# A change to a kernel

A Trainium2 kernel in raw Bass. Each change is traced through the code before it is run; then its result is given, and at the end why.

## The inputs

From the reference program:

~~~python
kernel_name = 'mk_flamingo_gated_d2_seqx_r4_0aa5ad'
~~~

The reference program's inputs, by name, type and shape:

~~~text
x: float32 [16, 128, 256]
ctx_1024: float32 [16, 128, 256]
mask_BxS2_bf0: bool [16, 128]
mask_BxSxS2_ik0: int32 [16, 128, 128]
g_xattn: float32 [2]
g_ffn: float32 [2]
L0_xattn_Wq: float32 [256, 256]
L0_xattn_bq: float32 [256]
L0_xattn_Wk: float32 [256, 256]
L0_xattn_bk: float32 [256]
L0_xattn_Wv: float32 [256, 256]
L0_xattn_bv: float32 [256]
L0_ffn_router_w1: float32 [256, 128]
L0_ffn_router_w2: float32 [128, 16]
L0_ffn_w1: float32 [16, 256, 512]
L0_ffn_w2: float32 [16, 256, 512]
L0_ffn_w3: float32 [16, 512, 256]
L1_xattn_w_q: float32 [256, 256]
L1_xattn_w_k: float32 [256, 256]
L1_xattn_w_v: float32 [256, 256]
L1_xattn_w_o: float32 [256, 256]
L1_xattn_b_o: float32 [256]
L1_ffn_router_w: float32 [256, 32]
L1_ffn_w_gate: float32 [32, 256, 192]
L1_ffn_w_up: float32 [32, 256, 192]
L1_ffn_w_down: float32 [32, 192, 256]
L1_ffn_sh_gate: float32 [256, 512]
L1_ffn_sh_up: float32 [256, 512]
L1_ffn_sh_down: float32 [512, 256]
L1_ffn_sh_gate_w: float32 [256, 1]
~~~

## The kernel

This version passes the check below. Parts that the changes do not touch are left out, as marked.

~~~python
import concourse.bass as bass
from concourse import mybir
from contextlib import ExitStack
ACT = mybir.ActivationFunctionType
ALU = mybir.AluOpType
AX_X = mybir.AxisListType.X
F32 = mybir.dt.float32
BF16 = mybir.dt.bfloat16
F32R = mybir.dt.float32r
I32 = mybir.dt.int32
U8 = mybir.dt.uint8
U32 = mybir.dt.uint32
B, S, D = 16, 128, 256
# ... lines 14 to 26 left out
class Resident:
    def __init__(self, nc, ctx):
        def sb(name, shape, dt=F32):
            return ctx.enter_context(nc.sbuf_tensor(name, shape, dt))
# ... lines 31 to 43 left out
        self.banks = [ctx.enter_context(nc.psum_tensor(f"bank{i}", [128, 512], F32)) for i in range(8)]
# ... lines 45 to 78 left out
def attention0_phase(nc, r, a, rows, shares, w_raw, raw_in, xtok, xn_dram, x_dram):
# ... lines 80 to 85 left out
    NJ, NG, HP = STRIPS, HS, 32
    S_BANKS, PT_BANKS, OT = r.banks[0:4], r.banks[4:6], r.banks[7]
    KV, LOW, HIGH = r.banks[6], r.banks[6][:, 0:D], r.banks[6][:, D:2 * D]
# ... lines 89 to 91 left out
    UNIT_BANKS = (r.banks[0], r.banks[1], r.banks[2], r.banks[3], r.banks[6], r.banks[5])
# ... lines 93 to 96 left out
    with ExitStack() as ctx:
        def sb(name, shape, dt=F32):
            return ctx.enter_context(nc.sbuf_tensor("b0_" + name, shape, dt))
        def sem(name):
            return ctx.enter_context(nc.semaphore("b0_" + name))
# ... lines 102 to 117 left out
        P = [sb(f"P{n}", [128, NJ, NG, S]) for n in range(2)]
# ... lines 119 to 129 left out
        hid = P[0][:, :, :, :].rearrange("p j g s -> p (j g s)")
# ... lines 131 to 143 left out
        XK, HID, LOGITS = (r.banks[0:2], r.banks[2:4]), (r.banks[6], r.banks[5]), (r.banks[7], r.banks[4])
        TURNED = r.banks[0:2]
# ... lines 146 to 225 left out
        def _(pool):
# ... lines 227 to 300 left out
            for q in range(B // 4):
                gather_token(nc, r, xtok, rows, xn_dram, 0, q)
        @block.tensor
        def _(pe):
# ... lines 305 to 329 left out
            def scores(b):
# ... lines 331 to 338 left out
                for g in range(NG):
                    for j in range(NJ):
                        rows = slice(HP * j, HP * (j + 1))
                        last = nc.tensor.matmul(S_BANKS[j][:, g * S:(g + 1) * S], qT[b % 2][rows, g, :],
                                                kT[b % 2][rows, g, :], start=False, stop=g == NG - 1)
# ... lines 344 to 394 left out
            def logits(g):
# ... lines 396 to 398 left out
                for n in range(NB):
                    b = g * NB + n
                    at_col = PAD - (b % HB) * E0
                    last = nc.tensor.matmul(LOGITS[b // HB][:, 0:S], w2[:, at_col:at_col + 128], hid[:, b * S:(b + 1) * S],
# ... lines 403 to 405 left out
            def next_layer(u):
                if u >= 6:
                    pe.wait_ge(unit_sb, u - 3)
                if u < NKEYS:
                    g, half = u // 2, u % 2
                    for k in range(KD):
                        last = nc.tensor.matmul(unit_bank(u)[:, :].rearrange("p (b s) -> p b s", b=CG),
                                                wk1[:, k, half * 128:(half + 1) * 128], cT[:, g * CG:(g + 1) * CG, k, :],
# ... lines 414 to 472 left out
        def _(act):
# ... lines 474 to 484 left out
            def take_p(b, j):
# ... lines 486 to 488 left out
                nc.scalar.copy(pT[j % 2][:, :, :].rearrange("p g s -> p (g s)"), pt_bank(b, j + 1)[:, :]).then_inc(pt_sb, 1)
            def take_sums(b):
# ... lines 491 to 493 left out
                nc.scalar.copy(osT[:, :, :].rearrange("p j s -> p (j s)"), OT[:, :]).then_inc(osT_sb, 1)
# ... lines 495 to 500 left out
            for whole, parts in ((wkv, wkv_parts), (wq, wq_parts)):
                nc.scalar.copy(parts[0][:, :, :], whole[:, :, :]).then_inc(w_hi, 1)
# ... lines 503 to 507 left out
            def take_group(g):
                act.wait_ge(xt_ps, g + 1)
                nc.scalar.copy(rT[:, 1, g * NB * S:(g + 1) * NB * S], XK[g % 2][1][:, :]).then_inc(xt1_sb, 1)
            def silu(g):
                act.wait_ge(h_ps, g + 1)
                nc.scalar.activation(hid[:, g * NB * S:(g + 1) * NB * S], HID[g % 2][:, :], ACT.Silu).then_inc(h_sb, 1)
            def take_unit(u):
                act.wait_ge(unit_ps, u + 1)
                if u < NKEYS:
                    g, half = u // 2, u % 2
                    nc.scalar.copy(r.kT[:, half, g * CG:(g + 1) * CG, :].rearrange("p b s -> p (b s)"), unit_bank(u)[:, :]
                                   ).then_inc(unit_sb, 1)
                else:
# ... lines 521 to 523 left out
                    nc.scalar.copy(r.V[:, n:n + 2, :].rearrange("p b d -> p (b d)"), unit_bank(u)[:, :]).then_inc(unit_sb, 1)
# ... lines 525 to 570 left out
        def _(dve):
# ... lines 572 to 750 left out
            nc.vector.scalar_tensor_tensor(out=rows[:, :, :].rearrange("p e j -> p j e"),
# ... lines 752 to 768 left out
class Attention1Inputs:
# ... lines 770 to 772 left out
    def __init__(self, nc, ctx):
        def sb(name, shape, dt=F32):
            return ctx.enter_context(nc.sbuf_tensor("b1_" + name, shape, dt))
# ... lines 776 to 799 left out
def attention1_phase(nc, r, a, early, w_raw, shared_in, x_dram, wgu, wgu_in):
    NJ, NG, NC, HP = STRIPS, 4, early.NC, 32
    S_BANKS, PT_BANKS, OT = r.banks[0:4], r.banks[4:6], r.banks[7]
    LOW, HIGH = r.banks[6][:, 0:D], r.banks[6][:, D:2 * D]
# ... lines 804 to 815 left out
    with ExitStack() as ctx:
        def sb(name, shape, dt=F32):
            return ctx.enter_context(nc.sbuf_tensor("b1_" + name, shape, dt))
        def sem(name):
            return ctx.enter_context(nc.semaphore("b1_" + name))
# ... lines 821 to 829 left out
        P = [late[:, n * NJ * NG * S:(n + 1) * NJ * NG * S].rearrange("p (j g s) -> p j g s", j=NJ, g=NG) for n in range(2)]
# ... lines 831 to 901 left out
        def _(pe):
            def next_values(u):
                for n in range(2):
                    b = 2 * u + n
                    for k in range(KD):
                        first = (b % 4 * KD + k) * S
                        last = nc.tensor.matmul(r.banks[u][:, n * D:(n + 1) * D], w_raw[b // 4][:, first:first + S], wv[:, k, :],
                                                start=k == 0, stop=k == KD - 1)
                last.then_inc(unit_ps, 1)
            def turn_rows(t):
                rows = []
                if t + 3 < B:
# ... lines 914 to 916 left out
                    rows.append((LOW, xb[(t + 3) % 2][:, :]))
                if t >= 1:
# ... lines 919 to 921 left out
                    rows.append((HIGH, osb[(t - 1) % 2][:, :, :].rearrange("p h e -> p (h e)")))
                for out, x in rows:
# ... lines 924 to 926 left out
            def queries_and_output(t):
                pe.wait_ge(turned_sb, t + 3)
                if t + 2 < B:
                    for half in range(2):
                        for k in range(KD):
                            last = nc.tensor.matmul(LOW[:, half * S:(half + 1) * S], wq[:, k, half * 128:(half + 1) * 128],
# ... lines 933 to 947 left out
            def scores(b):
                pe.wait_ge(q_sb, b + 1)
                for g in range(NG):
                    for j in range(NJ):
                        rows = slice(HP * j, HP * (j + 1))
                        last = nc.tensor.matmul(S_BANKS[j][:, g * S:(g + 1) * S], qz[b % 2][rows, g % 2, g // 2, :],
                                                r.kT[rows, g // 2, ORDER[b], :], start=False, stop=g == NG - 1)
# ... lines 955 to 1024 left out
        def _(act):
# ... lines 1026 to 1031 left out
            def take_p(b, j):
# ... lines 1033 to 1035 left out
                nc.scalar.copy(pT[j % 2][:, :, :].rearrange("p g s -> p (g s)"), pt_bank(b, TURN_USE[j])[:, :]).then_inc(pt_sb, 1)
# ... lines 1037 to 1039 left out
            def take_values(u):
                act.wait_ge(unit_ps, u + 1)
                n = EARLY_V + 2 * u
                nc.scalar.copy(r.V[:, n:n + 2, :].rearrange("p b d -> p (b d)"), r.banks[u][:, :]).then_inc(unit_sb, 1)
# ... lines 1044 to 1065 left out
        def _(dve):
# ... lines 1067 to 1074 left out
            def take_turned(t):
                dve.wait_ge(turned_ps, t + 4)
                part = slice(0 if t + 3 < B else 1, 2 if t >= 1 else 1)
                nc.vector.tensor_copy(turned[t % 2][:, part, :, :].rearrange("p o k s -> p (o k s)"),
                                      r.banks[6][:, part.start * D:part.stop * D]).then_inc(turned_sb, 1)
# ... lines 1080 to 1166 left out
def gather_token(nc, r, xtok, rows, xn_dram, e, q):
    nc.gpsimd.indirect_dma_start(
        out=xtok[q][:, :], out_offset=None, in_=xn_dram[:, :],
        in_offset=bass.IndirectOffsetOnAxis(ap=rows[:, e, q:q + 1], axis=0)).then_inc(r.tok_in[q // 4], 16)
def experts0_phase(nc, r, a, rows, shares, w_raw, raw_in, xtok, xn_dram, x_dram, early):
    NH, NQ, NF = 2, 8, 2 * KF0
    SLOTS = 4 * 128
# ... lines 1174 to 1176 left out
    with ExitStack() as ctx:
        def sb(name, shape, dt=F32):
            return ctx.enter_context(nc.sbuf_tensor("e0_" + name, shape, dt))
        def sem(name):
            return ctx.enter_context(nc.semaphore("e0_" + name))
# ... lines 1182 to 1186 left out
        hid = [sb(f"hid{n}", [128, SLOTS]) for n in range(2)]
# ... lines 1188 to 1194 left out
        XK, G_BANK, U_BANK, EO = r.banks[0:2], r.banks[2:4], r.banks[4:6], r.banks[6:8]
# ... lines 1196 to 1209 left out
        def _(pool):
            def gather(e, h):
                pool.wait_ge(xt_ps, (e - 1) * NH + h + 1)
                for q in range(h * 4, h * 4 + 4):
                    gather_token(nc, r, xtok, rows, xn_dram, e, q)
            def scatter(e, q):
# ... lines 1216 to 1218 left out
                nc.gpsimd.indirect_dma_start(
                    out=x_dram[:, :], out_offset=bass.IndirectOffsetOnAxis(ap=rows[:, e, q:q + 1], axis=0),
                    in_=y[q][:, :], in_offset=None, compute_op=ALU.add).then_inc(added[q // 4], 16)
            for q in range(4, NQ):
                gather_token(nc, r, xtok, rows, xn_dram, 0, q)
# ... lines 1224 to 1230 left out
        def _(pe):
# ... lines 1232 to 1254 left out
            def down(e, v, q):
                h, p = q // 4, q % 4
                if p == 0:
                    pe.wait_ge(hidden_sb, e * NF + (h + 1) * KF0)
                pe.wait_ge(y_sb, e * NQ + q - 1 + A_Y)
                hi, lo = w_parts[v][2]
                terms = [(x, w, f) for x, w in ((hidden[0], hi), (hidden[1], hi), (hidden[0], lo)) for f in range(KF0)]
                for x, w, f in terms:
                    last = nc.tensor.matmul(EO[q % 2][:, 0:D], x[:, h * KF0 + f, p * 128:(p + 1) * 128],
                                            w[:, f * D:(f + 1) * D],
                                            start=(x, w, f) == terms[0], stop=(x, w, f) == terms[-1])
                last.then_inc(eo_ps, 1)
            def turn(i, first_turn, last_turn):
                for v in range(2):
# ... lines 1269 to 1273 left out
                    for q in range(NQ):
                        if more and q in TURN_AT:
                            turn_over(e + 1, TURN_AT.index(q))
                        down(e, v, q)
# ... lines 1278 to 1283 left out
        def _(act):
            for s, ahead in ((sg_sb, A_SG), (hid_sb, A_HID), (y_sb, A_Y), (xg_sb, A_XG), (eo_ps, A_EO)):
                act.sem_inc(s, ahead)
            def split_weights(e, v, n, more=True):
# ... lines 1288 to 1290 left out
                nc.scalar.copy(w_parts[v][n][0][:, :], w_raw[n][:, :]).then_inc(w_hi, 1)
            def split_tokens(e, v, h):
                act.wait_ge(xt_ps, e * NH + h + 1)
                for k in range(KD):
                    nc.scalar.copy(xg[v][0][:, k, h * SLOTS:(h + 1) * SLOTS], XK[k][:, :]).then_inc(xg_hi, 1)
            def turn(i, first_turn, last_turn):
                for v in range(2):
                    e = i * 2 + v
                    more = not (last_turn and v == 1)
                    for f in range(NF):
# ... lines 1301 to 1304 left out
                        nc.scalar.copy(hidden[0][:, f, :], hid[f % 2][:, :]).then_inc(hi_sb, 1)
# ... lines 1306 to 1327 left out
        def _(dve):
# ... lines 1329 to 1338 left out
            def turn(i, first_turn, last_turn):
                for v in range(2):
                    e = i * 2 + v
                    more = not (last_turn and v == 1)
                    for f in range(NF):
# ... lines 1344 to 1348 left out
                        nc.vector.tensor_tensor(hid[f % 2][:, :], sg[f % 2][:, :], U_BANK[f % 2][:, :], ALU.mult
                                                ).then_inc(hid_sb, 1)
                        dve.wait_ge(hi_sb, n + 1)
                        nc.vector.tensor_tensor(hidden[1][:, f, :], hid[f % 2][:, :], hidden[0][:, f, :].bitcast(F32),
# ... lines 1353 to 1366 left out
FT = F1 // 3
KFS = FS // 128
TT, PT = 64, 128
PAIRS = -(-(B * S * TOPK + E1 * (TT - 1)) // PT)
def routing1_phase(nc, r, a, pair, w_raw, spare, shared_in, wgu, wgu_in, w4, tile_expert, tile_rows, tile_dest, xn_dram, xt, x_in):
# ... lines 1372 to 1374 left out
    with ExitStack() as ctx:
        def sb(name, shape, dt=F32):
            return ctx.enter_context(nc.sbuf_tensor("d1_" + name, shape, dt))
        def sem(name):
            return ctx.enter_context(nc.semaphore("d1_" + name))
# ... lines 1380 to 1383 left out
        wd = w_raw[2][:, :].rearrange("p (k n) -> p k n", k=KFS)
# ... lines 1385 to 1391 left out
        TILE_WORDS = UNITS * 2 * PAIRS
        table_bf = sb("table", [128, 12 * B * E1], BF16)
        ex, expert, member, totals, mine, before = (
            table_bf[:, 2 * n * B * E1:2 * (n + 1) * B * E1].bitcast(F32).rearrange("p (b e) -> p b e", b=B) for n in range(6))
# ... lines 1396 to 1407 left out
        earlier = sb("earlier", [128, 128], BF16)
# ... lines 1409 to 1422 left out
        places = sb("places", [128, PT])
        tiles = sb("tiles", [128, PAIRS])
# ... lines 1425 to 1428 left out
        same_tile = table_bf[:, NMAP * TILE_WORDS:NMAP * TILE_WORDS + UNITS * PAIRS].rearrange("p (u n) -> p u n", u=UNITS)
        found, empty = (upto[:, :, :].rearrange("p b e -> p (b e)")[:, n * PAIRS:(n + 1) * PAIRS] for n in range(2))
        clipped = sb("clipped", [128, PAIRS], I32)
# ... lines 1432 to 1434 left out
        (wr_in, xb_sb, xt_ps, xt0_sb, xt1_sb, l_ps, made, max_sb, ex_sb, sig_sb, mem_sb, cnt_ps, te_sb, te_ps,
         place_sb, tile_sb, map_ps, g_ps, sg_sb, u_ps, us_sb, hid_sb, y_ps, y_sb, rows_sb, chain) = (sem(n) for n in (
             "wr_in", "xb_sb", "xt_ps", "xt0_sb", "xt1_sb", "l_ps", "made", "max_sb", "ex_sb", "sig_sb",
             "mem_sb", "cnt_ps", "te_sb", "te_ps", "place_sb", "tile_sb", "map_ps", "g_ps", "sg_sb", "u_ps", "us_sb", "hid_sb", "y_ps",
# ... lines 1439 to 1441 left out
        XK, LOG = (r.banks[0:2], r.banks[2:4]), r.banks[4:8]
        G_BANK, U_BANK, Y = r.banks[0:2], r.banks[2:4], r.banks[6:8]
        BEFORE, TOTALS = r.banks[4], r.banks[5]
        MAP, TE = r.banks[4], r.banks[5]
# ... lines 1446 to 1458 left out
        def _(pool):
# ... lines 1460 to 1464 left out
            iota(places[:, :], [[1, PT]])
            iota(tiles[:, :], [[1, PAIRS]])
# ... lines 1467 to 1504 left out
        def _(pe):
# ... lines 1506 to 1532 left out
            def down(i, between=None):
                pe.wait_ge(hid_sb, (i + 1) * KFS)
                for n in range(NB):
                    if i > 0 and n % 2 == 0:
                        pe.wait_ge(y_sb, (i - 1) * NB + n + 2)
                    for f in range(KFS):
                        last = nc.tensor.matmul(Y[n // 2][:, n % 2 * D:(n % 2 + 1) * D], hidden[i % 2][:, f, n * S:(n + 1) * S], wd[:, f, :],
                                                start=f == 0, stop=f == KFS - 1)
                    last.then_inc(y_ps, 1)
                    if between is not None:
                        between(n)
            def find(n):
# ... lines 1545 to 1549 left out
                for u in range(UNITS):
                    last = nc.tensor.matmul(MAP[:, 0:2 * PAIRS], at_place[n % NMAP][:, u, :],
# ... lines 1552 to 1584 left out
            down(0)
            up(2, name_experts)
            down(1, lambda n: find(2 + n // 2) if n % 2 == 1 else None)
            up(3, lambda f: find(4 + f))
            down(2)
            down(3)
        @block.scalar
        def _(act):
            for t in range(NT):
                act.wait_ge(xt_ps, t + 1)
                nc.scalar.copy(xT[:, 1, t * NB * S:(t + 1) * NB * S], XK[t % 2][1][:, :]).then_inc(xt1_sb, 1)
# ... lines 1596 to 1598 left out
            for m in range(NT * KFS):
# ... lines 1600 to 1604 left out
                nc.scalar.copy(us[m % 2][:, :], U_BANK[m % 2][:, :]).then_inc(us_sb, 1)
        @block.vector
        def _(dve):
# ... lines 1608 to 1611 left out
            def added(i):
                for n in range(NB):
                    b = i * NB + n
                    if n % 2 == 0:
                        dve.wait_ge(y_ps, b + 2)
                    nc.vector.scalar_tensor_tensor(out=r.X[:, b, :], in0=Y[n // 2][:, n % 2 * D:(n % 2 + 1) * D],
                                                   scalar=sig[:, b:b + 1], in1=r.X[:, b, :], op0=ALU.mult, op1=ALU.add
                                                   ).then_inc(y_sb, 1)
            def gated(i, first, end):
                for f in range(first, end):
                    m = i * KFS + f
                    dve.wait_ge(us_sb, m + 1)
                    if f == 0:
                        dve.wait_ge(hid_sb, i * KFS)
                        dve.wait_ge(y_ps, (i - 1) * NB)
                    nc.vector.tensor_tensor(hidden[i % 2][:, f, :], sg[f % 2][:, :], us[f % 2][:, :], ALU.mult
                                            ).then_inc(hid_sb, 1)
            def mark_tile(n):
# ... lines 1630 to 1634 left out
                ch.link(nc.vector.tensor_tensor(
                    same_tile, tiles[:, :].rearrange("p (o n) -> p o n", o=1).broadcast_to((128, UNITS, PAIRS)),
                    tile_of[:, :, :].rearrange("p b (k o) -> p (b k) o", o=1)[:, part, :].broadcast_to((128, UNITS, PAIRS)), ALU.is_equal))
                nc.vector.tensor_tensor(
                    at_tile[n % NMAP], same_tile.rearrange("p u (o n) -> p u o n", o=1).broadcast_to((128, UNITS, 2, PAIRS)),
                    value[:, part, :].rearrange("p u (v o) -> p u v o", o=1).broadcast_to((128, UNITS, 2, PAIRS)), ALU.mult
                    ).then_inc(tile_sb, 1)
                if n % 2 == 0:
                    nc.vector.tensor_tensor(
                        at_place[n % NMAP], places[:, :].rearrange("p (o n) -> p o n", o=1).broadcast_to((128, UNITS, PT)),
                        place_of[:, :, :].rearrange("p b (k o) -> p (b k) o", o=1)[:, part, :].broadcast_to((128, UNITS, PT)), ALU.is_equal
# ... lines 1646 to 1664 left out
            nc.vector.tensor_tensor(ex[:, :, :], logits, along(negmax[:, :], E1), ALU.add).then_inc(max_sb, 1)
            dve.wait_ge(ex_sb, 1)
            ch.link(nc.vector.tensor_reduce(sums[:, :], ex[:, :, :], AX_X, ALU.add))
            ch.link(nc.vector.reciprocal(rs[:, :], sums[:, :]))
            nc.vector.tensor_scalar(ez1[:, :], ez[:, :], 1.0, None, ALU.add)
            ch.link(nc.vector.tensor_tensor(ex[:, :, :], ex[:, :, :], along(rs[:, :], E1), ALU.mult))
            ch.link(nc.vector.reciprocal(sig[:, :], ez1[:, :]))
            nc.vector.tensor_scalar(sig[:, :], sig[:, :], r.gates[:, 3:4], None, ALU.mult)
            for b in range(B):
                last = nc.vector.max(top[:, b, :], ex[:, b, :])
            ch.link(last)
            for b in range(B):
                last = nc.vector.max_index(top_at[:, b, :], top[:, b, :], ex[:, b, :])
            ch.link(last)
            nc.vector.tensor_reduce(s4[:, :], top[:, :, 0:TOPK], AX_X, ALU.add)
            ch.link(nc.vector.tensor_copy(at[:, :, :], top_at[:, :, 0:TOPK]))
            nc.vector.reciprocal(i4[:, :], s4[:, :])
            for k in range(TOPK):
                last = nc.vector.tensor_tensor(choice[k][:, :, :], expert[:, :, :],
                                               at[:, :, k:k + 1].broadcast_to((128, B, E1)), ALU.is_equal)
            ch.link(last)
            ch.link(nc.vector.tensor_tensor(member[:, :, :], choice[0][:, :, :], choice[1][:, :, :], ALU.add))
            ch.link(nc.vector.tensor_tensor(member[:, :, :], member[:, :, :], choice[2][:, :, :], ALU.add))
            nc.vector.tensor_tensor(member_bf[:, :].rearrange("p (b e) -> p b e", b=B), member[:, :, :], choice[3][:, :, :], ALU.add
                                    ).then_inc(mem_sb, 1)
            ch.link(nc.vector.tensor_scalar(i4[:, :], i4[:, :], r.gates[:, 3:4], None, ALU.mult))
            nc.vector.tensor_tensor(w4[:, :, :], top[:, :, 0:TOPK], along(i4[:, :], TOPK), ALU.mult)
            ch.link(nc.vector.tensor_copy(upto[:, 0, :], zeros[:, :]))
            dve.wait_ge(cnt_ps, 1)
            nc.vector.tensor_copy(before[:, :, :].rearrange("p b e -> p (b e)"), BEFORE[:, :])
            ch.link(nc.vector.tensor_copy(totals[:, :, :].rearrange("p b e -> p (b e)"), TOTALS[:, :]))
            for b in range(B):
                ch.link(nc.vector.tensor_tensor(upto[:, b + 1, :], upto[:, b, :], totals[:, b, :], ALU.add))
            ch.link(nc.vector.tensor_scalar(whole[:, :], upto[:, B, :], float(TT - 1), None, ALU.add))
            ch.link(nc.vector.tensor_scalar(tiled[:, :], whole[:, :], TT.bit_length() - 1, None, ALU.logical_shift_right))
            ch.link(nc.vector.tensor_copy(ntiles[:, :], tiled[:, :]))
            ch.link(nc.vector.tensor_tensor_scan(ends[:, :], ntiles[:, :], zeros[:, :], 0.0, ALU.add, ALU.add))
            for u in range(2):
                last = nc.vector.tensor_scalar(done[:, u, :], ends[:, :], tile_at[:, u:u + 1], None, ALU.is_le)
            ch.link(last)
            ch.link(nc.vector.tensor_reduce(te[:, :], done[:, :, :], AX_X, ALU.add))
            nc.vector.tensor_scalar(te[:, :], te[:, :], float(E1 - 1), None, ALU.min).then_inc(te_sb, 1)
            ch.link(nc.vector.tensor_tensor(first[:, :], ends[:, :], ntiles[:, :], ALU.subtract))
            ch.link(nc.vector.tensor_scalar(first[:, :], first[:, :], float(TT), None, ALU.mult))
            ch.link(nc.vector.tensor_tensor(before[:, :, :], before[:, :, :], upto[:, 0:B, :], ALU.add))
            ch.link(nc.vector.tensor_tensor(before[:, :, :], before[:, :, :],
                                            first[:, :].rearrange("p (o e) -> p o e", o=1).broadcast_to((128, B, E1)), ALU.add))
            for k in range(TOPK):
                ch.link(nc.vector.tensor_tensor(mine[:, :, :], choice[k][:, :, :], before[:, :, :], ALU.mult))
                ch.link(nc.vector.tensor_reduce(slotf[:, :, k], mine[:, :, :], AX_X, ALU.add))
            ch.link(nc.vector.tensor_copy(slot[:, :, :], slotf[:, :, :]))
            nc.vector.tensor_scalar(parts[0][:, :, :], slot[:, :, :], PT.bit_length() - 1, None, ALU.logical_shift_right)
            ch.link(nc.vector.tensor_scalar(parts[1][:, :, :], slot[:, :, :], PT - 1, None, ALU.bitwise_and))
            nc.vector.tensor_copy(tile_of[:, :, :], parts[0][:, :, :])
            nc.vector.tensor_copy(place_of[:, :, :], parts[1][:, :, :]).then_inc(parts_sb, 1)
            added(0)
            dve.wait_ge(parts_sb, 1)
            for n in range(2):
                mark_tile(n)
            dve.wait_ge(te_ps, 1)
            nc.vector.tensor_copy(tile_expert[:, :, :], TE[0:1, 0:256].rearrange("p (u n) -> p u n", u=2)[:, :, 0:PAIRS])
            mark_tile(2)
            gated(2, 0, 2)
            mark_tile(3)
            mark_tile(4)
            gated(2, 2, KFS)
            mark_tile(5)
            mark_tile(6)
            added(1)
            mark_tile(7)
            gated(3, 0, 3)
            dve.wait_ge(map_ps, ROUNDS)
            nc.vector.tensor_scalar(empty, MAP[:, PAIRS:2 * PAIRS], 0.0, 2.0 ** 20, ALU.is_equal, ALU.mult)
            ch.link(nc.vector.tensor_scalar(found, MAP[:, 0:PAIRS], float(TOPK * B), -1.0, ALU.mult, ALU.add))
            ch.link(nc.vector.tensor_tensor(found, found, MAP[:, PAIRS:2 * PAIRS], ALU.add))
            ch.link(nc.vector.tensor_tensor(tile_dest[:, :], found, empty, ALU.add))
            ch.link(nc.vector.tensor_scalar(clipped[:, :], tile_dest[:, :], TOPK.bit_length() - 1, B * S - 1,
                                            ALU.logical_shift_right, ALU.bitwise_and))
            nc.vector.tensor_copy(tile_rows[:, :], clipped[:, :]).then_inc(rows_sb, 1)
            gated(3, 3, KFS)
# ... lines 1745 to 1751 stand in the diff
        def sb(name, shape, dt=F32):
            return ctx.enter_context(nc.sbuf_tensor("e1_" + name, shape, dt))
        def sem(name):
            return ctx.enter_context(nc.semaphore("e1_" + name))
        wt = [[w_raw[v][:, 0:KD * 2 * F1], sb(f"wt{v}_1", [128, KD * 2 * F1])] for v in range(NBUF)]
        NY = 4
        picked = [spare[:, :, :].rearrange("p (u k) d -> p u k d", u=2)]
        idle = [r.kT[:, :, :, :].rearrange("p o b s -> p (o b s)"), r.V[:, :, :].rearrange("p b d -> p (b d)")]
        whole = 2 * TOPK * D
# ... lines 1761 to 1771 stand in the diff
        xt_ps, xt_sb, wt0_sb, wt1_sb, gu_ps, sg_sb, hid_sb, ht_ps, ht_sb, y_ps, y_sb = (sem(n) for n in (
            "xt_ps", "xt_sb", "wt0_sb", "wt1_sb", "gu_ps", "sg_sb", "hid_sb", "ht_ps", "ht_sb", "y_ps", "y_sb"))
        diag = [sb(f"diag{n}", [128, TOPK, 128]) for n in range(2)]
# ... lines 1775 to 1781 stand in the diff
        @block.sync
        def _(sp):
            def load_down(t):
                for u in range(2):
                    e = sp.value_load(tile_expert[0:1, u, t:t + 1], min_val=0, max_val=E1 - 1)
                    sp.dma_start(wd[t % NDOWN // 2][t % 2][u].rearrange("p c n -> p (c n)"),
                                 a["L1_down"][bass.ds(e, 1), :, :].rearrange("o p n -> p (o n)")).then_inc(wd_in[t % NDOWN], 16)
            for t in range(NDOWN):
                load_down(t)
            for t in range(PAIRS - NDOWN):
                sp.wait_ge(y_ps, t + 1)
                load_down(t + NDOWN)
            for v in range(NXT):
                sp.wait_ge(y_out[v], 16 * len(range(v, PAIRS, NXT)))
            rows = ys_dram.rearrange("(s n u k) d -> s n (u k d)", n=B // 2, u=2, k=TOPK)
            def load_pair(n):
                sp.dma_start(picked[n % NY][:, :, :, :].rearrange("p u k d -> p (u k d)"), rows[:, n, :]).then_inc(p_in[n % NY], 16)
            for n in range(NY):
                load_pair(n)
            for n in range(B // 2):
                sp.wait_ge(even_sb, n + 1)
                if n + NY < B // 2:
                    sp.wait_ge(odd_ps, n + 1)
                    load_pair(n + NY)
                sp.dma_start(out[2 * n, :, :], r.X[:, 2 * n, :]).then_inc(even_out, 16)
            sp.wait_ge(even_out, 16 * B // 2)
        @block.gpsimd
        def _(pool):
            def gather(t):
                pool.wait_ge(xt_ps, t - NXT + 1)
                nc.gpsimd.indirect_dma_start(
                    out=xt[t % NXT][:, :], out_offset=None, in_=xn_dram[:, :],
                    in_offset=bass.IndirectOffsetOnAxis(ap=tile_rows[:, t:t + 1], axis=0)).then_inc(x_in[t % NXT], 16)
            def scatter(t):
                pool.wait_ge(y_sb, t + 1)
                nc.gpsimd.indirect_dma_start(
                    out=ys_dram[:, :], out_offset=bass.IndirectOffsetOnAxis(ap=tile_dest[:, t:t + 1], axis=0),
                    in_=yt[t % NXT][:, :], in_offset=None, bounds_check=TOPK * B * S - 1, oob_is_err=False
                    ).then_inc(y_out[t % NXT], 16)
            for t in range(0, PAIRS, 2):
                for u in (t, t + 1):
                    if u + NXT < PAIRS:
                        gather(u + NXT)
                for u in (t, t + 1):
                    scatter(u)
        @block.tensor
        def _(pe):
            def turn_over(t):
                pe.wait_ge(x_in[t % NXT], (t // NXT + 1) * 16)
                for k in range(KD):
                    last = nc.tensor.transpose(XT[t % 2][:, k * PT:(k + 1) * PT], xt[t % NXT][:, k * 128:(k + 1) * 128],
                                               r.ident[:, :])
                last.then_inc(xt_ps, 1)
            def up(t):
                pe.wait_ge(wt0_sb, t + 1)
                pe.wait_ge(wt1_sb, t + 1)
                pe.wait_ge(xt_sb, t + 1)
                if t >= 2:
                    pe.wait_ge(hid_sb, t - 1)
                for k in range(KD):
                    for u in range(2):
                        last = nc.tensor.matmul(GU[t % 2][half(u), 0:2 * F1], xT[t % 2][:, k, half(u)],
                                                wt[t % NBUF][u][:, k * 2 * F1:(k + 1) * 2 * F1], start=k == 0, stop=k == KD - 1)
                last.then_inc(gu_ps, 1)
# ... lines 1846 to 1852 stand in the diff
                for s in range(2):
                    pe.wait_ge(wd_in[(t + s) % NDOWN], ((t + s) // NDOWN + 1) * 32)
                pe.wait_ge(ht_sb, t // 2 + 1)
                if t >= 2:
                    pe.wait_ge(y_sb, t)
# ... lines 1858 to 1864 stand in the diff
            for t in (0, 1):
                turn_over(t)
            for t in (0, 1):
                up(t)
            for t in (2, 3):
                turn_over(t)
            for t in range(0, PAIRS, 2):
                if t + 2 < PAIRS:
                    up(t + 2)
                    up(t + 3)
                turn_hidden(t)
# ... lines 1876 to 1882 stand in the diff
                pe.wait_ge(diag_sb, n + 1)
                if n >= 2:
                    pe.wait_ge(odd_sb, n - 1)
                nc.tensor.matmul(XT[n % 2][:, 0:D], r.ident[:, :], r.X[:, 2 * n + 1, :], start=True, stop=False)
                for k in range(TOPK):
                    last = nc.tensor.matmul(XT[n % 2][:, 0:D], diag[n % 2][:, k, :], picked[n % NY][:, 1, k, :],
                                            start=False, stop=k == TOPK - 1)
                last.then_inc(odd_ps, 1)
        @block.scalar
        def _(act):
            def take_weights(t):
                e = act.value_load(tile_expert[0:1, 0, t:t + 1], min_val=0, max_val=E1 - 1)
                nc.scalar.copy(wt[t % NBUF][0][:, :], wgu[:, bass.ds(e, 1), :].rearrange("p o n -> p (o n)")
                               ).then_inc(wt0_sb, 1)
            def gate(t):
                act.wait_ge(gu_ps, t + 1)
# ... lines 1899 to 1905 stand in the diff
            gate(0)
            take_weights(NBUF)
            gate(1)
            for t in range(0, PAIRS, 2):
                if t + 2 < PAIRS:
                    gate(t + 2)
                    gate(t + 3)
                take_hidden(t)
                if t + 4 < PAIRS:
                    take_weights(t + 4)
                    take_weights(t + 5)
            def spread(n):
                if n >= 2:
                    act.wait_ge(odd_ps, n - 1)
                for k in range(TOPK):
                    last = nc.scalar.activation(diag[n % 2][:, k, :], r.ident[:, :], ACT.Copy, scale=w4[:, 2 * n + 1, k:k + 1])
                last.then_inc(diag_sb, 1)
            spread(0)
            spread(1)
            for n in range(B // 2):
                act.wait_ge(odd_ps, n + 1)
                nc.scalar.copy(r.X[:, 2 * n + 1, :], XT[n % 2][:, 0:D]).then_inc(odd_sb, 1)
                if n + 2 < B // 2:
                    spread(n + 2)
                act.wait_ge(odd_sb, n + 1)
                act.dma_start(out[2 * n + 1, :, :], r.X[:, 2 * n + 1, :]).then_inc(odd_out, 16)
            act.wait_ge(odd_out, 16 * B // 2)
        @block.vector
        def _(dve):
            def take_weights(t):
                e = dve.value_load(tile_expert[0:1, 1, t:t + 1], min_val=0, max_val=E1 - 1)
                nc.vector.tensor_copy(wt[t % NBUF][1][:, :], wgu[:, bass.ds(e, 1), :].rearrange("p o n -> p (o n)")
                                      ).then_inc(wt1_sb, 1)
            def take_tokens(t):
                dve.wait_ge(xt_ps, t + 1)
                nc.vector.tensor_copy(xT[t % 2][:, :, :].rearrange("p k t -> p (k t)"), XT[t % 2][:, 0:D]).then_inc(xt_sb, 1)
            def gated(t):
                dve.wait_ge(sg_sb, t + 1)
                nc.vector.tensor_tensor(hid[t // 2 % 2][:, :, t % 2, :], sg[t % 2][:, :].rearrange("p (c n) -> p c n", c=3),
                                        GU[t % 2][:, F1:2 * F1].rearrange("p (c n) -> p c n", c=3), ALU.mult).then_inc(hid_sb, 1)
            def take_result(t):
                dve.wait_ge(y_ps, t + 1)
                if t >= NXT:
                    dve.wait_ge(y_out[t % NXT], (t // NXT) * 16)
                nc.vector.tensor_copy(yt[t % NXT][:, :], Y[t % 2][:, 0:D]).then_inc(y_sb, 1)
            dve.wait_ge(wgu_in, 16 * E1 // WGU_STEP)
            take_tokens(0)
            take_tokens(1)
            for t in range(NBUF):
                take_weights(t)
            gated(0)
            take_tokens(2)
            take_weights(NBUF)
            gated(1)
            take_tokens(3)
            for t in range(0, PAIRS, 2):
                if t + 2 < PAIRS:
                    gated(t + 2)
                    gated(t + 3)
                if t + 4 < PAIRS:
                    take_tokens(t + 4)
# ... lines 1967 to 1974 stand in the diff
                for k in range(TOPK):
                    last = nc.vector.scalar_tensor_tensor(
                        out=r.X[:, 2 * n, :], in0=picked[n % NY][:, 0, k, :], scalar=w4[:, 2 * n, k:k + 1],
                        in1=r.X[:, 2 * n, :], op0=ALU.mult, op1=ALU.add)
                    if k < TOPK - 1:
                        ch.link(last)
                last.then_inc(even_sb, 1)
def build(nc, a, out):
    with ExitStack() as ctx:
        r = Resident(nc, ctx)
        xn_dram, x_dram = (nc.dram_tensor(n, (B * S, D), F32, kind="Internal").ap() for n in ("xn_dram", "x_dram"))
        rows = ctx.enter_context(nc.sbuf_tensor("rows", [128, E0, B // 2], I32))
        shares = ctx.enter_context(nc.sbuf_tensor("shares", [128, E0, B // 2], F32))
        w_raw = [ctx.enter_context(nc.sbuf_tensor(f"w{n}", [128, KD * F0], F32)) for n in range(3)]
        raw_in = ctx.enter_context(nc.semaphore("raw_in"))
        spare = ctx.enter_context(nc.sbuf_tensor("spare", [128, B // 2, D], F32))
        xtok = [spare[:, q, :] for q in range(B // 2)]
        attention0_phase(nc, r, a, rows, shares, w_raw, raw_in, xtok, xn_dram, x_dram)
        early = Attention1Inputs(nc, ctx)
        experts0_phase(nc, r, a, rows, shares, w_raw, raw_in, xtok, xn_dram, x_dram, early)
        wgu_in, shared_in = (ctx.enter_context(nc.semaphore(n)) for n in ("wgu_in", "shared_in"))
        wgu = ctx.enter_context(nc.sbuf_tensor("wgu", [128, E1, KD * 2 * F1], F32))
        attention1_phase(nc, r, a, early, w_raw, shared_in, x_dram, wgu, wgu_in)
        stats_phase(nc, r, "ln_ffn1", clear=sorted(nc.released_uncleared_semaphores), measured=True)
        w4 = ctx.enter_context(nc.sbuf_tensor("w4", [128, B, TOPK], F32))
        ys_dram = nc.dram_tensor("ys_dram", (TOPK * B * S, D), F32, kind="Internal").ap()
        with ExitStack() as moe:
            NXT = 8
            tile_expert = moe.enter_context(nc.sbuf_tensor("tile_expert", [1, 2, PAIRS], I32))
            tile_rows, tile_dest = (moe.enter_context(nc.sbuf_tensor(n, [128, PAIRS], I32)) for n in ("tile_rows", "tile_dest"))
            pair = [early.wq, early.wv, early.wo, moe.enter_context(nc.sbuf_tensor("wk", [128, KD, D], F32))]
            xt = [early.bo[:, :]] + [early.small[:, n:n + 2, :].rearrange("p n s -> p (n s)") for n in (0, 2)]
            xt += [moe.enter_context(nc.sbuf_tensor(f"xt{v}", [128, D], F32)) for v in range(len(xt), NXT)]
            x_in = [moe.enter_context(nc.semaphore(f"x_in{v}")) for v in range(NXT)]
            routing1_phase(nc, r, a, pair, w_raw, spare, shared_in, wgu, wgu_in, w4, tile_expert, tile_rows, tile_dest, xn_dram, xt, x_in)
            experts1_phase(nc, r, a, pair, w_raw, spare, w4, tile_expert, tile_rows, tile_dest, xn_dram, ys_dram, wgu, wgu_in, xt, x_in, out)
def kernel(**inputs):
    import numpy as np
    import concourse.bacc as bacc
    from concourse.bass_utils import run_bass_kernel_spmd as run
    def by_partition(w):
        w = np.asarray(w)
        rows = w.reshape(*w.shape[:-2], w.shape[-2] // 128, 128, w.shape[-1])
        return rows.swapaxes(-3, -2).reshape(*w.shape[:-2], 128, -1)
    laid_out = {
        "x": np.asarray(inputs["x"]).transpose(1, 0, 2),
        "ctx_p": np.asarray(inputs["ctx_1024"]).transpose(2, 0, 1).reshape(KD, 128, B, S).transpose(1, 2, 0, 3),
        "mask_pad": np.asarray(inputs["mask_BxS2_bf0"]),
        "mask_BxSxS2_ik0": inputs["mask_BxSxS2_ik0"],
        "L0_wq": by_partition(np.asarray(inputs["L0_xattn_Wq"]).T),
        "L0_wkv": by_partition(np.concatenate([np.asarray(inputs["L0_xattn_Wk"]).T, np.asarray(inputs["L0_xattn_Wv"]).T], axis=1)),
        "L1_wq": by_partition(np.asarray(inputs["L1_xattn_w_q"]).T),
        "L1_wk": by_partition(np.asarray(inputs["L1_xattn_w_k"]).T),
        "L1_wv": by_partition(np.asarray(inputs["L1_xattn_w_v"]).T),
        "L1_router_and_gate_w": np.concatenate([np.asarray(inputs["L1_ffn_router_w"]),
                                                np.asarray(inputs["L1_ffn_sh_gate_w"])], axis=1),
        "L1_gate_up": np.stack([np.asarray(inputs["L1_ffn_w_gate"]), np.asarray(inputs["L1_ffn_w_up"])], axis=2)
                      .reshape(E1, KD, 128, 2 * F1).transpose(0, 2, 1, 3).reshape(E1, 128, KD * 2 * F1),
        "L1_down": np.asarray(inputs["L1_ffn_w_down"]).reshape(E1, 3, FT, D).transpose(0, 2, 1, 3).reshape(E1, FT, 3 * D),
        "L1_wo": by_partition(np.asarray(inputs["L1_xattn_w_o"]).T.reshape(2, STRIPS, 2, DH, D).transpose(1, 0, 2, 3, 4)
                              .reshape(D, D)),
    }
    for name in ("g_xattn", "g_ffn", "L0_xattn_bq", "L0_xattn_bk", "L0_xattn_bv", "L1_xattn_b_o", "L0_ffn_router_w2"):
        laid_out[name] = inputs[name]
    for name in ("L0_ffn_router_w1", "L0_ffn_w1", "L0_ffn_w2", "L0_ffn_w3", "L1_ffn_sh_gate", "L1_ffn_sh_up", "L1_ffn_sh_down"):
        laid_out[name] = by_partition(inputs[name])
    nc = bacc.Bacc("TRN2", target_bir_lowering=False, num_devices=1)
    arrays, args = {}, {}
    for name, value in laid_out.items():
        value = np.ascontiguousarray(value)
        arrays[f"in_{name}"] = value
        args[name] = nc.dram_tensor(f"in_{name}", value.shape, U8 if value.dtype == bool else mybir.dt.from_np(value.dtype), kind="ExternalInput").ap()
    out = nc.dram_tensor("out", (B, S, D), F32, kind="ExternalOutput").ap()
    build(nc, args, out)
    return run(nc, [arrays], core_ids=[0]).results[0]["out"]
~~~

## The check

Each version is built for the chip and then run in the instruction-level simulator with its race detector on. The run must end, and the outputs must be finite and agree with the reference within bounds. A version can fail by a data race, a semaphore race, a deadlock, NaN or inf, wrong values, a read of memory that it has not written, or a refusal by the build. The simulator fills memory that was never written with NaN and refuses most reads of bytes that still belong to an earlier tile.

## Change 1, to the kernel above

~~~diff
--- before.py
+++ after.py
@@ -1745,7 +1745,7 @@
             added(2)
             added(3)
 def experts1_phase(nc, r, a, pair, w_raw, spare, w4, tile_expert, tile_rows, tile_dest, xn_dram, ys_dram, wgu, wgu_in, xt, x_in, out):
-    NBUF, NDOWN = 3, 6
+    NBUF, NDOWN = 3, 8
     NXT = len(x_in)
     HALVES = (slice(0, FT), slice(FT, 2 * FT))
     with ExitStack() as ctx:
@@ -1761,11 +1761,11 @@
         picked += [t[:, n * whole:(n + 1) * whole].rearrange("p (u k d) -> p u k d", u=2, k=TOPK)
                    for t, n in ((idle[0], 0), (idle[0], 1), (idle[1], 0))]
         rest = idle[1][:, whole:2 * whole]
-        wd = [[[p[rows, u, 0:3, :] for u in range(2)] for rows in HALVES] for p in picked[1:NDOWN // 2 + 1]]
+        wd = [[[p[rows, u, 0:3, :] for u in range(2)] for rows in HALVES] for p in picked]
         xT = [sb(f"xT{v}", [128, KD, PT]) for v in range(2)]
         sg = [sb(f"sg{v}", [PT, F1]) for v in range(2)]
         hid = [sb(f"hid{v}", [PT, 3, 2, FT]) for v in range(2)]
-        hidT = sb("hidT", [2 * FT, 3, PT])
+        hidT = [sb(f"hidT{v}", [2 * FT, 3, PT]) for v in range(2)]
         yt = [t[:, KD * 2 * F1:] for t in w_raw] + [rest[:, v * D:(v + 1) * D] for v in range(4, 8)] + [sb("yt", [128, D])]
         y_out = [sem(f"y_out{v}") for v in range(NXT)]
         wd_in = [sem(f"wd_in{v}") for v in range(NDOWN)]
@@ -1775,7 +1775,7 @@
         p_in = [sem(f"p_in{n}") for n in range(NY)]
         even_sb, diag_sb, odd_ps, odd_sb, chain = (sem(n) for n in ("even_sb", "diag_sb", "odd_ps", "odd_sb", "dve_chain"))
         even_out, odd_out = sem("even_out"), sem("odd_out")
-        XT, GU, HT, Y = r.banks[0:2], r.banks[2:4], r.banks[4], r.banks[6:8]
+        XT, GU, HT, Y = r.banks[0:2], r.banks[2:4], r.banks[4:6], r.banks[6:8]
         def half(u):
             return slice(u * TT, (u + 1) * TT)
         block = ctx.enter_context(nc.Block(no_gpsimd_drain=True))
@@ -1846,7 +1846,7 @@
             def turn_hidden(t):
                 pe.wait_ge(hid_sb, t + 2)
                 for c in range(3):
-                    last = nc.tensor.transpose(HT[:, c * PT:(c + 1) * PT], hid[t // 2 % 2][:, c, :, :].rearrange("p s n -> p (s n)"),
+                    last = nc.tensor.transpose(HT[t // 2 % 2][:, c * PT:(c + 1) * PT], hid[t // 2 % 2][:, c, :, :].rearrange("p s n -> p (s n)"),
                                                r.ident[:, :])
                 last.then_inc(ht_ps, 1)
             def down(t):
@@ -1858,7 +1858,7 @@
                 for c in range(3):
                     for s in range(2):
                         for u in range(2):
-                            last = nc.tensor.matmul(Y[s][half(u), 0:D], hidT[HALVES[s], c, half(u)],
+                            last = nc.tensor.matmul(Y[s][half(u), 0:D], hidT[t // 2 % 2][HALVES[s], c, half(u)],
                                                     wd[t % NDOWN // 2][s][u][:, c, :], start=c == 0, stop=c == 2)
                         if c == 2:
                             last.then_inc(y_ps, 1)
@@ -1876,7 +1876,9 @@
                 if t + 4 < PAIRS:
                     turn_over(t + 4)
                     turn_over(t + 5)
-                down(t)
+                if t >= 2:
+                    down(t - 2)
+            down(PAIRS - 2)
             pe.wait_ge(xt_sb, PAIRS)
             for n in range(B // 2):
                 pe.wait_ge(p_in[n % NY], (n // NY + 1) * 16)
@@ -1899,7 +1901,9 @@
                 nc.scalar.activation(sg[t % 2][:, :], GU[t % 2][:, 0:F1], ACT.Silu).then_inc(sg_sb, 1)
             def take_hidden(t):
                 act.wait_ge(ht_ps, t // 2 + 1)
-                nc.scalar.copy(hidT[:, :, :].rearrange("p c t -> p (c t)"), HT[:, 0:3 * PT]).then_inc(ht_sb, 1)
+                if t >= 4:
+                    act.wait_ge(y_ps, t - 2)
+                nc.scalar.copy(hidT[t // 2 % 2][:, :, :].rearrange("p c t -> p (c t)"), HT[t // 2 % 2][:, 0:3 * PT]).then_inc(ht_sb, 1)
             act.wait_ge(wgu_in, 16 * E1 // WGU_STEP)
             for t in range(NBUF):
                 take_weights(t)
@@ -1967,8 +1971,11 @@
                     take_tokens(t + 5)
                     take_weights(t + 4)
                     take_weights(t + 5)
-                take_result(t)
-                take_result(t + 1)
+                if t >= 2:
+                    take_result(t - 2)
+                    take_result(t - 1)
+            take_result(PAIRS - 2)
+            take_result(PAIRS - 1)
             ch = Chain(dve, chain)
             for n in range(B // 2):
                 dve.wait_ge(p_in[n % NY], (n // NY + 1) * 16)
~~~

### Trace

1. Hunks, in order.
 - `NBUF, NDOWN = 3, 8`: the ring of down-weight slots grows from 6 to 8, and the list `wd_in` from 6 to 8 semaphores.
 - `wd ... for p in picked`: `picked[0]`, the view of `spare`, joins the ring.
 - `hidT` becomes two tensors `[2 * FT, 3, PT]`.
 - `HT` becomes `r.banks[4:6]`, so bank 5 is new.
 - `turn_hidden` writes `HT[t // 2 % 2]`, and `down` reads `hidT[t // 2 % 2]`.
 - The PE loop runs `down(t - 2)` in trip t, with `down(PAIRS - 2)` after the loop.
 - `take_hidden` adds `act.wait_ge(y_ps, t - 2)` for t >= 4 and indexes both rings.
 - DVE takes results t-2 and t-1 in trip t, and the last two after the loop.

2. Sizes. `BEFORE[:, :]` is 512 wide and holds B*E1 elements, so E1 = 32. `spare` is [128, 8, 256] and is split as (u k), u=2, so TOPK = 4. PAIRS = ceil((8192 + 32*63)/128) = ceil(79.75) = 80, so t runs 0, 2, ..., 78. The transpose output fills 128 partitions, which matches 2*FT = 128, FT = 64, F1 = 192.

3. The `wd` ring. `picked` is one view of `spare` plus three views of `idle`, so four entries. `t % NDOWN // 2` parses as (t % 8) // 2 and gives 0..3, all present. Slot t % 8 maps to entry and half: t=0 is entry 0 rows 0:64, t=1 entry 0 rows 64:128, t=7 entry 3 rows 64:128. `p[rows, u, 0:3, :]` of `spare` has k stride 256 and d stride 1, so `"p c n -> p (c n)"` merges, and it ends at element 1792 of 2048 for u=1. Shape and layout are legal.

4. Refill of the ring. The sync engine does `sp.wait_ge(y_ps, t + 1)` and then `load_down(t + NDOWN)`, for t = 0..71. Tile 8 overwrites slot 0 after y_ps >= 1. In `down(0)` the increment for s=0 sits on the c==2, u=1 matmul, after every s=0 matmul. The Trainium skill (TensorE) states that matmuls complete in program order, so slot 0 is free. Tile 79 waits for y_ps >= 72, so tile 71 is done. Each slot gets two DMAs of 16, and `down` waits `((t + s) // NDOWN + 1) * 32`: tile 8 waits for 64 on `wd_in[0]`, which only its own two loads complete. The next increments on that semaphore follow tile 8's y_ps increment, hence the wait. Closed.

5. Is `spare` free at the start and at the end? It is now filled at block start, where previously it was first written by `load_pair(0)`. Its use in `routing1_phase` is partly in left-out lines, but that use lies in an earlier block, as do the uses of `r.kT` and `r.V`; no printed line of `experts1_phase` uses `spare` outside `picked`. At the end, `load_pair(0)` overwrites `picked[0]` after every `y_out[v]` reaches 16*10 = 160. Each scatter follows y_sb, which follows y_ps, so all 80 tiles' reads by PE are over. Closed for the printed lines.

6. HT reuse. `turn_hidden(4)` writes bank 4, read by `take_hidden(0)`. PE has no direct wait there. Does anything order it? Trip 2 ran `down(0)`, which waits `ht_sb >= 1`, and PE then goes on to trip 4. For general t, `down(t-4)` in trip t-2 waits `ht_sb >= (t-4)//2 + 1`, exactly the copy that frees the bank. t=2 writes bank 5, which no other printed name in this phase holds (`XT` 0-1, `GU` 2-3, `Y` 6-7). t=78 uses bank 5, freed by `down(74)` in trip 76. ACT reading bank 4 while PE writes bank 5 is no collision, since the Trainium skill (PSUM) forbids only the same bank and quadrant. Closed by the wait in `down`.

7. `hidT` reuse. `take_hidden(4)` rewrites `hidT[0]`, read by `down(0)`, which brings y_ps to 2; the wait is t-2 = 2. At t=40 the wait is 38 and `down(36)` ends at 38. At t=78 it is 76 and `down(74)` ends at 76. t=0 and t=2 are first writes to separate tensors. `down(t)` waits `ht_sb >= t // 2 + 1` before reading the whole copy: `down(2)` in trip 4 needs 2, from `take_hidden(2)`. Both indices use the same t. Closed.

8. `hid`, `sg`, `xT`, `XT`. `gated(t+4)` overwrites the hid slot read by `turn_hidden(t)`; it follows `gate(t+4)`, so `up(t+4)`, which PE issues after `turn_hidden(t)`; matmul order closes it. `XT` is reused by `turn_over(t+4)` after `up(t+2)` and `up(t+3)` waited `xt_sb`. None of these relied on the moved `down`. The delay drops no wait used by `up`: `hid_sb` comes from `gated`, which DVE runs before `take_result`.

9. Y and results. `down(t-2)` waits `y_sb >= t - 2`. In trip 4, `down(2)` needs y_sb 2, from `take_result(0)` and `(1)` in DVE trip 2. Those need y_ps 2, from `down(0)` in PE trip 2. `down(78)` needs 78, made in DVE trip 78 by results 76 and 77, fed by `down(76)` in PE trip 78. DVE's final two results then get y_ps 79 and 80. All 80 are taken once, in order.

10. Deadlock through ACT or Pool? `take_hidden(t)` waits for `down(t-4)`, PE trip t-2, which needs `take_hidden(t-4)` and DVE trip t-4 only. No cycle. Pool issues `gather(k+8)` after `scatter(k-1)`, which needs y_sb >= k, made in DVE trip k. PE needs `gather(t+4)` in trip t, so k = t-4, which needs `down(t-6)` of PE trip t-4. That is earlier by two trips. In DVE trip t-4, `take_tokens(t)` and `(t+1)` come before results and need `turn_over(t)` and `(t+1)`, which PE issues in trip t-4 before `down(t-6)`; their gathers need y_sb >= t-4 at most as far as DVE trip t-4's predecessors: for `turn_over(t)`, k = t-8, hence y_sb >= t-8. No cycle. `take_result(8)` waits for `scatter(0)`, long issued: its `gather(8)` and `gather(9)` need xt_ps 1 and 2 only. Closed.

11. Operands and space. `hidT[..][HALVES[s], c, half(u)]` is [64, 64] at partition 0 or 64, matched with `wd` rows at the same partitions. ACT reads PSUM and writes SBUF, legal. `hidT` adds 3*128*4 = 1536 bytes per partition, and two semaphores are added. `wgu` alone is 98304 bytes; the full SBUF total cannot be formed, since Resident and Attention1Inputs are mostly left out.

12. Weighing. No fault is met. The riskiest new access is `turn_hidden` rewriting an `HT` bank without its own wait; `pe.wait_ge(ht_sb, t // 2 + 1)` in `down`, two tiles behind, closes it. The residue is the SBUF total and the unseen use of `spare` in the earlier block. The forecast is a pass.

Verdict before the run: it passes the check (chance of passing: 85 in 100).

### Result

The version passed the check.

## Why change 1 passed

A near version failed with a data race:

~~~text
PsumBankConflict: PSUM bank conflict (core 0): PE WRITE(bank4) and the earlier Activation READ(bank4) both use PSUM bank 4, partitions 0-31, and nothing orders them: the earlier instruction is Activation instruction #1421 and engine PE is only synchronized with Activation instructions through #1420.
Prior Instruction I-16966 : ACT TensorCopy wait:S[e1_y_ps]>=74 out=[dt.float32@e1_hidT0_set:[[384, 128], [1, 384]]] in=[dt.float32@bank4_set:[[512, 128], [1, 384]]]  update:S[e1_ht_sb]++1
[cut]
~~~

From that version to this one:

~~~diff
--- before.py
+++ after.py
@@ -1776,5 +1776,5 @@
         even_sb, diag_sb, odd_ps, odd_sb, chain = (sem(n) for n in ("even_sb", "diag_sb", "odd_ps", "odd_sb", "dve_chain"))
         even_out, odd_out = sem("even_out"), sem("odd_out")
-        XT, GU, HT, Y = r.banks[0:2], r.banks[2:4], r.banks[4], r.banks[6:8]
+        XT, GU, HT, Y = r.banks[0:2], r.banks[2:4], r.banks[4:6], r.banks[6:8]
         def half(u):
             return slice(u * TT, (u + 1) * TT)
@@ -1847,5 +1847,5 @@
                 pe.wait_ge(hid_sb, t + 2)
                 for c in range(3):
-                    last = nc.tensor.transpose(HT[:, c * PT:(c + 1) * PT], hid[t // 2 % 2][:, c, :, :].rearrange("p s n -> p (s n)"),
+                    last = nc.tensor.transpose(HT[t // 2 % 2][:, c * PT:(c + 1) * PT], hid[t // 2 % 2][:, c, :, :].rearrange("p s n -> p (s n)"),
                                                r.ident[:, :])
                 last.then_inc(ht_ps, 1)
@@ -1904,5 +1904,5 @@
                 if t >= 4:
                     act.wait_ge(y_ps, t - 2)
-                nc.scalar.copy(hidT[t // 2 % 2][:, :, :].rearrange("p c t -> p (c t)"), HT[:, 0:3 * PT]).then_inc(ht_sb, 1)
+                nc.scalar.copy(hidT[t // 2 % 2][:, :, :].rearrange("p c t -> p (c t)"), HT[t // 2 % 2][:, 0:3 * PT]).then_inc(ht_sb, 1)
             act.wait_ge(wgu_in, 16 * E1 // WGU_STEP)
             for t in range(NBUF):
~~~

The bank that `turn_hidden` writes was the likeliest place to break. With `down(t - 2)` in trip t, PE's newest wait on a copy before `turn_hidden(t)` is the `ht_sb` wait of `down(t - 4)`, four tiles back. Before `turn_hidden(78)`, `down(74)` has waited for `ht_sb` 38, the copy of t = 74. With `HT[t // 2 % 2]`, t = 78 writes bank 5, last read by that very copy.

The near version kept one bank, `r.banks[4]`. Its message names the ACT copy waiting for `e1_y_ps` >= 74, which is `take_hidden(76)`; the PE write is likely `turn_hidden(78)`. Nothing orders that pair. In earlier trips `up(t + 2)` waits on `wt0_sb`, and `take_weights` raises it after the previous `take_hidden` on ACT. In trip 76 ACT issues no `take_weights(80)`, and PE's trip 78 has no `up`, so the accident ends. PE then knows ACT likely only through `gate(79)`, the instruction before the copy.

In the kernel before the change, `down(t)` in the same trip waited for the copy. The rule, from the PSUM skill page and the message: two engines on one bank and quadrant must be ordered. A chip run is not run.

The trace in hindsight. The forecast was right. Step 6 decided it: `down(t-4)` in trip t-2 waits for exactly the copy that frees the bank; for t = 78 that is `ht_sb` 38.

One false step. Step 10: "needs take_hidden(t-4) and DVE trip t-4 only". `down` also waits on `wd_in`; for t-4 and t-3 those loads, past the first eight, wait for `y_ps` t-11 and t-10, which are earlier, so no cycle follows.

Step 5 rested on left-out lines for the earlier use of `spare`, step 11 for the SBUF total, and step 2 inferred FT = 64. The pass settles that the space fits and that no reported race touches `spare`.

To carry over. When a consumer is moved a trip later in a software pipeline, check whether its wait was also what freed the producer's PSUM bank, and test the last trip, where waits from prefetching work are absent.
